# A change to a kernel

A Trainium2 kernel in raw Bass. Each change is traced through the code before it is run; then its result is given, and at the end why.

## The inputs

From the reference program:

~~~python
kernel_name = 'mk_adj_resnorm_d4_adj_r2_87b3a1'
~~~

The reference program's inputs, by name, type and shape:

~~~text
x: float32 [64, 128, 512]
adj: float32 [128, 128]
L0_gnn_bias: float32 [128]
L1_gnn_bias: float32 [512]
L2_gnn_W_lang: float32 [512, 512]
L2_gnn_W_grav: float32 [512, 512]
L2_gnn_W_V: float32 [512, 512]
L2_gnn_W_O: float32 [512, 512]
L2_gnn_gate_logit: float32 []
L2_gnn_log_sigma: float32 []
L3_gnn_bias: float32 [128]
~~~

## The kernel

This version passes the check below. Parts that the changes do not touch are left out, as marked.

~~~python
import concourse.bass as bass
from concourse import mybir
from contextlib import ExitStack, contextmanager
F32 = mybir.dt.float32
F16 = mybir.dt.float16
BF16 = mybir.dt.bfloat16
ALU = mybir.AluOpType
ACT = mybir.ActivationFunctionType
AX_X = mybir.AxisListType.X
ABSMAX = bass.bass_isa.ReduceOp.absmax
RMAX = bass.bass_isa.ReduceOp.max
B, P, N = 64, 128, 512
C = N // P
# ... lines 14 to 24 left out
S_RN = 2.0 ** 14
S_COL = 2.0 ** 15
S_W = 2.0 ** 13
# ... lines 28 to 36 left out
 NSQ_MAX, SX, SAN, F_B, TMP_A, TMP_B, HALF, TMP_C, PLUS_HALF) = range(25)
NSCAL = 25
def need(eng, sem, value):
    if isinstance(value, int) and value <= 0:
        return
    eng.wait_ge(sem, value)
# ... lines 43 to 51 left out
class Step:
    def __init__(self, i, rem, total):
        self.i, self.rem, self.total = i, rem, total
# ... lines 55 to 58 left out
    def slot(self, lag, ring=2):
        return (self.rem - lag) % ring
def pipeline(eng, total, depth, ring, step, ahead=0, special=0):
# ... lines 62 to 72 left out
def spread(t, width):
    return t.rearrange("p (n o) -> p n o", o=1).broadcast_to([t.shape[0], t.shape[1], width])
def chunks(t):
    return [t[:, c, :] for c in range(C)]
def grouped(t, parts=C):
    return t.rearrange("p (a b) -> p a b", a=parts)
class Chip:
    def __init__(self, nc, ctx):
        self.nc, self.ctx = nc, ctx
        self.n = 0
        self.taken = []
        self.X = self.sb(ctx, "x_all", [P, B, N])
        self.ident = self.sb(ctx, "ident", [P, P])
        self.ones = self.sb(ctx, "ones", [P, P])
        self.adj = self.sb(ctx, "adj", [P, P])
        self.sc = self.sb(ctx, "scalars", [P, NSCAL])
        self.wa_h, self.wa_l = (self.sb(ctx, n, [P, P], F16) for n in ("wa_h", "wa_l"))
        self.bias0 = self.sb(ctx, "bias0", [P, 1])
        self.bias3 = self.sb(ctx, "bias3", [P, 1])
        self.idle = {e: nc.alloc_semaphore(name=f"idle_{e}") for e in ("sp", "dve", "pool", "act")}
        self.work = [self.ps(ctx, f"work{i}") for i in range(C)]
        self.rn_rows = nc.dram_tensor("rn_rows", (B, N), F32, kind="Internal").ap()
    def sb(self, ctx, name, shape, dt=F32):
        self.n += 1
        return ctx.enter_context(self.nc.sbuf_tensor(f"{name}_{self.n}", shape, dt))
    def ps(self, ctx, name, shape=(P, N), dt=F32):
        self.n += 1
        return ctx.enter_context(self.nc.psum_tensor(f"{name}_{self.n}", list(shape), dt))
    def sem(self, name):
        self.n += 1
        self.taken.append(self.nc.alloc_semaphore(name=f"{name}_{self.n}"))
        return self.taken[-1]
# ... lines 105 to 112 left out
    def s(self, k):
        return self.sc[:, k:k + 1]
class Chain:
    def __init__(self, eng, sem):
        self.eng, self.sem, self.n = eng, sem, 0
# ... lines 118 to 123 left out
class ColumnScales:
    def __init__(self, k, rows_bank, scale, early, tiles):
        self.k, self.scale = k, scale
        self.rows = slice(0, P)
# ... lines 128 to 130 left out
        self.d, self.root, self.rn = (t[self.rows, :] for t in tiles)
        self.runs = [(tiles[2][rows, :], at) for rows, at in runs]
        self.chain, self.clamped, self.root_r, self.ready, self.stored, self.top = (k.sem(n) for n in (
            "rn_chain", "clamped", "root_ready", "rn_ready", "rn_stored", "nsq_top"))
    def clamp(self, dve):
        k = self.k
        k.nc.vector.tensor_scalar(self.d, self.src, 1.0 / self.scale, 1e-24, ALU.mult, ALU.max).then_inc(self.clamped, 1)
        dve.wait_ge(self.clamped, 1)
        k.nc.vector.tensor_reduce(k.sc[self.rows, NSQ_MAX:NSQ_MAX + 1], self.d, axis=AX_X, op=ALU.max).then_inc(self.top, 1)
    def take_root(self, act):
        act.wait_ge(self.clamped, 1)
        self.k.nc.scalar.activation(self.root, self.d, ACT.Ln).then_inc(self.root_r, 1)
        act.wait_ge(self.root_r, 1)
        self.k.nc.scalar.activation(self.rn, self.root, ACT.Exp, scale=-0.5).then_inc(self.chain, 1)
    def refine(self, dve):
        nc, d, root, rn = self.k.nc, self.d, self.root, self.rn
        dve.wait_ge(self.chain, 1)
        nc.vector.tensor_tensor(root, rn, rn, ALU.mult).then_inc(self.chain, 1)
        dve.wait_ge(self.chain, 2)
        nc.vector.scalar_tensor_tensor(root, d, -0.5 * S_RN, root, ALU.mult, ALU.mult).then_inc(self.chain, 1)
        dve.wait_ge(self.chain, 3)
        nc.vector.scalar_tensor_tensor(rn, root, 1.5 * S_RN, rn, ALU.add, ALU.mult).then_inc(self.ready, 1)
    def store(self, queue):
        queue.wait_ge(self.ready, 1)
        for rows, at in self.runs:
            queue.dma_start(self.k.rn_rows[at], rows).then_inc(self.stored, 16)
    def all_stored(self, eng):
        eng.wait_ge(self.stored, 16 * len(self.runs))
class PhaseScales:
    def __init__(self, k, bank, tiles, quads, row, sums, top_col):
        self.k, self.bank, self.quads, self.row, self.sums, self.top_col = k, bank, quads, row, sums, top_col
        self.d, self.root, self.rn = tiles
        self.chain, self.clamped, self.root_r, self.ready = (k.sem(n) for n in (
            "rn_chain", "clamped", "root_ready", "rn_ready"))
        self.stored = {q: k.sem(f"rn_stored{q}") for q in quads}
    def clamp(self, dve):
        dve.wait_ge(self.sums, 4 * (self.quads[-1] + 1))
        self.k.nc.vector.tensor_scalar(self.d, self.bank[:], 1.0, 1e-24, ALU.mult, ALU.max).then_inc(self.clamped, 1)
    def greatest(self, dve, tops):
        dve.wait_ge(self.clamped, 1)
        self.k.nc.vector.tensor_reduce(self.k.s(self.top_col), self.d, axis=AX_X, op=ALU.max).then_inc(tops, 1)
    def take_root(self, act):
        act.wait_ge(self.clamped, 1)
        self.k.nc.scalar.activation(self.root, self.d, ACT.Ln).then_inc(self.root_r, 1)
        act.wait_ge(self.root_r, 1)
        self.k.nc.scalar.activation(self.rn, self.root, ACT.Exp, scale=-0.5).then_inc(self.chain, 1)
        act.wait_ge(self.chain, 1)
        self.k.nc.scalar.activation(self.root, self.rn, ACT.Square).then_inc(self.chain, 1)
    def refine(self, dve):
        nc, d, root, rn = self.k.nc, self.d, self.root, self.rn
        dve.wait_ge(self.chain, 2)
        nc.vector.scalar_tensor_tensor(root, d, -0.5 * S_RN, root, ALU.mult, ALU.mult).then_inc(self.chain, 1)
        dve.wait_ge(self.chain, 3)
        nc.vector.scalar_tensor_tensor(rn, root, 1.5 * S_RN, rn, ALU.add, ALU.mult).then_inc(self.ready, 1)
    def store(self, queue):
        queue.wait_ge(self.ready, 1)
        for q in self.quads:
# ... lines 188 to 193 stand in the diff
TRIANGLE = C * (C + 1) // 2 * P
class Operand:
    def __init__(self, k, mix, n, name, regions, sum_col):
        self.k, self.name, self.regions, self.sum_col = k, name, regions, sum_col
        self.scale_col, self.inverse_col = {"wl": (W_WL, M_WL), "wg": (W_WG, M_WG), "m": (W_M, M_M)}[name]
        self.hi, self.lo = mix.w[f"{name}_h"], mix.w[f"{name}_l"]
        self.part, self.q, self.half = mix.part[:, n, :], mix.fro[:, n:n + 1], mix.half[:, n:n + 1]
        self.prod, self.sq, self.sum, self.q_in, self.chain, self.scale_r, self.tmp_r, self.hi_r, self.lo_r = (
            k.sem(f"{name}_{n}") for n in ("product", "squares", "square_sum", "norm_in", "scale_chain", "scale_ready",
                                           "scaled", "hi", "lo"))
# ... lines 204 to 207 left out
    def multiply(self, d, left, right):
        for e in range(C):
            last = self.k.nc.tensor.matmul(self.regions[d], left[e][:, d * P:(d + 1) * P], right[e][:, self.cols(d)],
                                           start=(e == 0), stop=(e == C - 1))
        last.then_inc(self.prod, 1)
    def square_source(self, act, source, scratch):
        self.k.nc.scalar.activation(scratch, source, ACT.Square, accum_out=self.part[:, 0:1]).then_inc(self.sq, 1)
    def sum_source(self, pe):
        pe.wait_ge(self.sq, 1)
        self.k.nc.tensor.matmul(self.sum_col, self.k.ones[:], self.part[:, 0:1], start=True, stop=True,
                                skip_group_check=True).then_inc(self.sum, 1)
    def scales_on_vector(self, dve):
        k = self.k
        dve.wait_ge(self.sum, 1)
# ... lines 222 to 224 left out
        k.nc.vector.reciprocal(k.s(self.scale_col), k.s(self.inverse_col)).then_inc(self.chain, 1)
# ... lines 226 to 239 left out
        scale = self.k.s(self.scale_col)
# ... lines 241 to 246 left out
    def hi_of(self, act, ds, done):
        act.wait_ge(self.scale_r, 1)
        act.wait_ge(self.prod, done)
        for d in ds:
            for cs, src, scale in self.scaled_pieces(d):
                last = self.k.nc.scalar.activation(self.at(self.hi, d, cs), src, ACT.Copy, scale=scale)
            last.then_inc(self.hi_r, 1)
    def lo_of(self, dve, ds, done):
        dve.wait_ge(self.hi_r, done)
        for d in ds:
            for cs, src, scale in self.scaled_pieces(d):
                self.k.nc.vector.scalar_tensor_tensor(self.at(self.lo, d, cs), src, scale, self.at(self.hi, d, cs), ALU.mult,
                                                      ALU.subtract).then_inc(self.lo_r, 1)
# ... lines 260 to 274 left out
class MixWeights:
    def __init__(self, k, ctx, w, wl, wg, wv, wo):
# ... lines 277 to 279 left out
        self.win = {}
# ... lines 281 to 288 left out
    def load_value_weights(self, sp, ops):
# ... lines 290 to 292 left out
        for h, half in enumerate(halves):
            sp.dma_start(half.rearrange("p (c n) -> p c n", c=C // 2),
                         self.sources["wv"][h * 2 * P:(h + 1) * 2 * P].rearrange("(c p) n -> p c n", p=P)
                         ).then_inc(self.win["wv"], 16)
    def arrive(self, *names):
        self.win = {n: self.k.sem(f"{n}_in") for n in names}
    def during_load(self, banks, sum_col):
        self.arrive("wl", "wg", "wo", "wv")
        self.lang = Operand(self.k, self, 0, "wl", packed(banks)[0], sum_col)
    def during_topk(self, pair, diag, spare, tp0, tp1):
        regions, _ = packed([diag, spare, tp1])
# ... lines 304 to 308 left out
    def square_source(self, act, name):
        source, col, spare = {"wg": (self.b, 0, self.m.hi), "wo": (self.a, 1, self.m.lo)}[name]
        act.wait_ge(self.win[name], 16 if name == "wg" else 16 * C)
        self.k.nc.scalar.activation(spare[:].bitcast(BF16), source[:], ACT.Square,
                                    accum_out=self.norm_part[:, col:col + 1]).then_inc(self.src_sq, 1)
    def square_value_source(self, act, h):
        act.wait_ge(self.win["wv"], 32)
        spare = (self.grav.hi, self.grav.lo)[h][:, 0:C // 2 * N].bitcast(BF16).rearrange("p (c n) -> p c n", c=C // 2)
        self.k.nc.scalar.activation(spare, self.value_halves[h], ACT.Square,
                                    accum_out=self.norm_part[:, 2 + h:3 + h]).then_inc(self.src_sq, 1)
    def sum_sources(self, pe):
        pe.wait_ge(self.src_sq, C)
        ones, part, cols = self.k.ones, self.norm_part, self.norm_cols
        self.k.nc.tensor.matmul(cols[:, 0:2], ones[:], part[:, 0:2], start=True, stop=True, skip_group_check=True)
        self.k.nc.tensor.matmul(cols[:, 2:3], ones[:], part[:, 2:3], start=False, stop=False, skip_group_check=True)
        self.k.nc.tensor.matmul(cols[:, 2:3], ones[:], part[:, 3:4], start=False, stop=True,
                                skip_group_check=True).then_inc(self.src_sum, 1)
# ... lines 326 to 335 left out
class Similarity:
    R = 4
    def __init__(self, k, layer, banks, buffers, late, ring=4):
        self.k, self.layer, self.late, self.ring = k, layer, late, ring
        self.pair, self.diag = banks
        self.rnb, self.unit, self.hi, self.lo = buffers
        self.rn_in = [k.sem(f"rn_in{r}") for r in range(ring)]
        self.unit_ready, self.hi_ready, self.lo_ready, self.gram_done = (k.sem(n) for n in (
            "unit_ready", "hi_ready", "lo_ready", "gram_done"))
        self.gmax_all, self.top_r, self.top_root, self.weights_r = (k.sem(n) for n in (
            "gmax_all", "top_ready", "top_root", "weights_chain"))
    def load(self, sp, base):
        for r in range(self.R):
            if not isinstance(base, int) or base > 0:
# ... lines 350 to 365 stand in the diff
        dve.wait_ge(self.rn_in[r], (base // self.R + 1) * 16)
        if not start:
            dve.wait_ge(self.hi_ready, b - self.R + 1)
            dve.wait_ge(self.lo_ready, b - self.R + 1)
        self.k.nc.vector.tensor_tensor(self.unit[:, r, :], self.k.X[:, b, :], self.rnb[:, r, :],
                                       ALU.mult).then_inc(self.unit_ready, 1)
    def lo_on_vector(self, dve, base, r, start=False):
        b = base + r
        dve.wait_ge(self.hi_ready, b + 1)
        if not start:
            dve.wait_ge(self.gram_done, b - self.R + 1)
        self.k.nc.vector.tensor_tensor(self.lo[:, r, :], self.unit[:, r, :], self.hi[:, r, :],
                                       ALU.subtract).then_inc(self.lo_ready, 1)
    def units(self, dve, base, start=False):
        for r in range(self.R):
            self.take_unit(dve, base, r, start)
        for r in range(self.R):
            self.lo_on_vector(dve, base, r, start)
    def take_hi(self, act, base, r, start=False):
        b = base + r
        act.wait_ge(self.unit_ready, b + 1)
        if not start:
            act.wait_ge(self.gram_done, b - self.R + 1)
        self.k.nc.scalar.activation(self.hi[:, r, :], self.unit[:, r, :], ACT.Copy).then_inc(self.hi_ready, 1)
    def gram(self, pe, base, r, first=False, final=False):
        nc, hi, lo, pair, diag = self.k.nc, self.hi, self.lo, self.pair, self.diag
        pe.wait_ge(self.lo_ready, base + r + 1)
        pe.wait_ge(self.hi_ready, base + r + 1)
        for i in range(C):
            stat = hi[:, r, i * P:(i + 1) * P]
            nc.tensor.matmul(pair[i][:], stat, lo[:, r, :], start=first, stop=False, skip_group_check=True)
            if i < C - 1:
                nc.tensor.matmul(pair[i][:, (i + 1) * P:], stat, hi[:, r, (i + 1) * P:], start=False,
                                 stop=final, skip_group_check=True)
            last = nc.tensor.matmul(diag[:, i * P:(i + 1) * P], stat, stat, start=(first and i == 0),
                                    stop=final, skip_group_check=True)
# ... lines 402 to 405 left out
    def greatest(self, pool):
        pool.wait_ge(self.late.top, 1)
        pool.partition_all_reduce(self.k.s(NSQ_MAX), self.k.s(NSQ_MAX), P, RMAX).then_inc(self.gmax_all, 1)
    def weights(self, dve, ahead=None):
        k, nc = self.k, self.k.nc
        ch = Chain(dve, self.weights_r)
        dve.wait_ge(self.gmax_all, 1)
        nc.vector.tensor_scalar(k.s(TMP_A), k.s(NSQ_MAX), 1e-30, None, ALU.max).then_inc(self.top_r, 1)
        ch(nc.vector.tensor_scalar(k.wa_h[:], k.adj[:], k.s(W_ADJ), None, ALU.mult))
        ch(nc.vector.scalar_tensor_tensor(k.wa_l[:], k.adj[:], k.s(W_ADJ), k.wa_h[:], ALU.mult, ALU.subtract))
        dve.wait_ge(self.top_root, 1)
        ch(nc.vector.reciprocal(k.s(TMP_A), k.s(TMP_B)))
        ch(nc.vector.tensor_scalar(k.s(SX), k.s(TMP_A), S_COL, None, ALU.mult))
        if ahead:
            ahead.on_vector(k, ch)
# ... lines 421 to 427 stand in the diff
    R, RING = Similarity.R, 5
    pair, diag = k.work, k.ps(ctx_out, "diag")
    x_in = [k.sem(f"x_in{q}") for q in range(CHUNKS)]
    small_in, consts, zeroed = k.sem("small_in"), k.sem("consts_set"), k.sem("ident_zeroed")
# ... lines 432 to 465 stand in the diff
            act.wait_ge(x_in[q], 16)
            need(act, sums, 4 * (q - 1))
            for j in js:
                nc.scalar.activation(squares[q % 2][j], k.X[:, 4 * q + j, :], ACT.Square).then_inc(sq_act, 1)
        def squares_on_vector(dve, q, js):
            dve.wait_ge(x_in[q], 16)
            need(dve, sums, 4 * (q - 1))
            for j in js:
                nc.vector.tensor_tensor(squares[q % 2][j], k.X[:, 4 * q + j, :], k.X[:, 4 * q + j, :],
                                        ALU.mult).then_inc(sq_dve, 1)
        def row_sums(pe, q):
            phase, i = phase_of[q], row_of[q]
            by_dve = 2 * sum(shared <= q for shared in SHARED)
# ... lines 479 to 486 stand in the diff
                                 skip_group_check=True).then_inc(sums, 1)
        with nc.Block() as block:
            @block.sync
            def _(sp):
                column = lambda t: t.rearrange("(p o) -> p o", o=1)
                single = lambda t: t.rearrange("(a b) -> a b", a=1).broadcast_to([P, 1])
                for q in range(CHUNKS):
                    sp.dma_start(k.X[:, 4 * q:4 * (q + 1), :],
                                 x[4 * q:4 * (q + 1)].rearrange("b l n -> l b n")).then_inc(x_in[q], 16)
                    if q == 0:
                        sp.dma_start(k.adj[:], adj).then_inc(small_in, 16)
                        sp.dma_start(k.bias0[:], column(b0)).then_inc(small_in, 16)
                        sp.dma_start(k.bias3[:], column(b3)).then_inc(small_in, 16)
                        sp.dma_start(k.s(GATE), single(gate)).then_inc(small_in, 16)
                        sp.dma_start(k.s(SIG), single(logsig)).then_inc(small_in, 16)
                    if q == 1:
# ... lines 503 to 509 stand in the diff
                pool.wait_ge(zeroed, 1)
                pool.memset(unit_col[:, RUN - 1:RUN], 1.0).then_inc(consts, 1)
                pool.memset(k.ones[:], 1.0).then_inc(consts, 1)
                pool.memset(k.ident[:], 0.0).then_inc(zeroed, 1)
                pool.memset(k.s(HALF), -0.5).then_inc(consts, 1)
                pool.memset(k.s(PLUS_HALF), 0.5).then_inc(consts, 1)
                pool.wait_ge(zeroed, 2)
                pool.affine_select(out=k.ident[:], in_=k.ident[:], compare_op=ALU.not_equal, fill=1.0, base=0,
# ... lines 518 to 529 stand in the diff
                phases[-1].store(pool)
                pool.wait_ge(sums, B)
                mix.load(pool, "wg", mix.b)
# ... lines 533 to 561 stand in the diff
                    if b == 44:
                        act.wait_ge(small_in, 80)
                        nc.scalar.activation(k.s(SIG), k.s(SIG), ACT.Exp, scale=-2.0)
                        nc.scalar.activation(k.s(GATE), k.s(GATE), ACT.Exp, scale=-1.0)
                sim.root_of_greatest(act)
# ... lines 567 to 627 stand in the diff
    nc = k.nc
    ranks_set, copied, tr, simsum, dsum, open_r, masked, rounds, a_ready, ch_s, scale_r = (k.sem(n) for n in (
        "ranks_set", "copied", "transposed", "sim_sum", "diag_added", "open_columns", "masked", "rounds", "a_ready", "chain",
        "column_scale"))
    SIM = 1.0 / (S_RN * S_RN * B)
    st, sd_r, search, cnt_b, bad_in, bad_row, bad_seen, flagged, pick = (k.sem(n) for n in (
        "stats", "deviation", "search", "counts_b", "worst_rows", "worst_in_row", "worst_seen", "flagged", "pick"))
# ... lines 635 to 637 left out
    with ExitStack() as ctx:
        raw, sim = ops.kept, ops.sim
# ... lines 640 to 650 left out
        tp = [ops.degrees, k.ps(ctx, "tp")]
        dr = tp[0]
        if mix:
            mix.during_topk(pair, diag, spare, *tp)
        if ahead:
            ahead.begin(k, spare, pair)
        with nc.Block() as block:
            @block.scalar
            def _(act):
                for i in range(C // 2):
                    nc.scalar.activation(raw[:, i, :], pair[i][:], ACT.Copy, scale=SIM).then_inc(copied, 1)
                def turned_weights(cs):
                    act.wait_ge(mix.woT_d, C)
                    act.wait_ge(mix.src_sq, 2)
                    for c in cs:
                        nc.scalar.activation(mix.a[:, c, :], pair[c][:], ACT.Copy).then_inc(mix.woT_c, 1)
# ... lines 667 to 707 left out
            def _(pe):
                def worst_to_row():
                    pe.wait_ge(bad_in, 1)
                    nc.tensor.matmul(dr[0:1, P:2 * P], worst[:], k.ident[:], start=True, stop=True,
                                     skip_group_check=True).then_inc(bad_row, 1)
# ... lines 713 to 883 left out
def propagate_and_mix_tokens(k, ops, bias, tokens, mix_head):
    nc = k.nc
    (xh_r, xl_r, xw_d, wh_r, wl_r, o_d, t_r, add_r, st_r, ag_r, ag2_r, rs_r, f1_r, f2_r, yh_r, yl_r, m_d, ln2_r) = (
        k.sem(n) for n in (
            "x_hi", "x_lo", "xw_done", "xw_hi", "xw_lo", "out_done", "out_biased", "added", "stats", "moments", "moments2",
            "rstd", "factor1", "shift2", "y_hi", "y_lo", "mix_done", "normed2"))
    ch_s = k.sem("chain")
# ... lines 891 to 893 left out
    an_h, an_l, wa_h, wa_l, kept, sim, dr = ops.an_h, ops.an_l, ops.wa_h, ops.wa_l, ops.kept, ops.sim, ops.degrees
    with ExitStack() as ctx:
        xh, xl = (k.sb(ctx, n, [P, 2, N], F16) for n in ("xh", "xl"))
        wh, wl = (k.sb(ctx, n, [P, 2, N], F16) for n in ("xwh", "xwl"))
# ... lines 898 to 907 left out
        R, depth = 4, 10
        X = k.X
# ... lines 910 to 913 left out
        with nc.Block() as block:
# ... lines 915 to 1088 left out
            def _(pe):
# ... lines 1090 to 1111 left out
                def step(s):
# ... lines 1113 to 1118 left out
                    if s.live(8):
                        b, r = s.at(8), s.slot(8)
                        bank = pm[s.slot(8, R)]
# ... lines 1122 to 1144 left out
def propagate(k, ops, bias, out, ahead):
# ... lines 1146 to 1149 left out
    ch_s = k.sem("chain")
    deg_c, deg_rt, dd_ready, deg_b, an_r, an_all, an_hi, an_lo, an_lp = (k.sem(n) for n in (
        "degree_clamped", "degree_root", "factors_ready", "row_factors", "an_rows", "an_scale", "an_hi", "an_lo", "an_lo_odd"))
    an_h, an_l, wa_h, wa_l, kept, sim, dr = ops.an_h, ops.an_l, ops.wa_h, ops.wa_l, ops.kept, ops.sim, ops.degrees
    stored = [k.sem(f"stored{i}") for i in range(4)]
    with ExitStack() as ctx:
        xh, xl = (k.sb(ctx, n, [P, 2, N], F16) for n in ("xh", "xl"))
        wh, wl = (k.sb(ctx, n, [P, 2, N], F16) for n in ("xwh", "xwl"))
# ... lines 1158 to 1165 left out
        R, depth = 4, 5
        X = k.X
# ... lines 1168 to 1171 left out
        with nc.Block() as block:
# ... lines 1173 to 1308 left out
            def _(pe):
                ahead.project_more(pe, 0)
                def step(s):
                    if isinstance(s.i, int) and s.i == 1:
# ... lines 1313 to 1317 left out
                        for bank in po:
                            nc.tensor.matmul(bank[:], wa_h[:], ahead.hi[:, 0, :], start=True, stop=False,
                                             skip_group_check=True).then_inc(opened, 1)
# ... lines 1321 to 1353 left out
class GraphOperands:
    def __init__(self, k, ctx, homes=None, degrees=None):
        self.an_h, self.an_l = (k.sb(ctx, n, [P, C, N], F16) for n in ("an_h", "an_l"))
        self.wa_h, self.wa_l = k.wa_h, k.wa_l
        self.kept, self.sim = homes or (k.sb(ctx, n, [P, C, N]) for n in ("kept", "sim"))
        self.degrees = degrees or k.ps(ctx, "degrees")
class MixHead:
    def __init__(self, k, ctx, w):
        self.k, self.w = k, w
        self.tl_d, self.tl_h, self.tl_l, self.tg_d = (k.nc.alloc_semaphore(name=n) for n in (
            "tl_done", "tl_hi", "tl_lo", "tg_done"))
        self.xT = k.sb(ctx, "xT0", [P, 2, G, C, P], F16)
        self.tl = k.sb(ctx, "tl", [P, 2, C, N], F16)
        self.homes = (self.xT[:].rearrange("p h j d t -> p (h j d t)").bitcast(F32).rearrange("p (c n) -> p c n", c=C),
                      self.tl[:].rearrange("p h c n -> p (h c n)").bitcast(F32).rearrange("p (c n) -> p c n", c=C))
    def begin(self):
        self.hi_r, self.lo_r, self.landed = (self.k.sem(n) for n in ("head_hi", "head_lo", "head_transposed"))
# ... lines 1371 to 1376 left out
    def transpose(self, sp):
        for h, ready in enumerate((self.hi_r, self.lo_r)):
            sp.wait_ge(ready, G)
            sp.dma_start_transpose(out=self.xT[:, h].rearrange("p j d t -> p (j d) t"),
                                   in_=self.tl[:, h].rearrange("p j n -> p (j n)")).then_inc(self.landed, 16)
        sp.wait_ge(self.landed, 32)
# ... lines 1383 to 1406 left out
class TokenWeights:
    def __init__(self, k, ctx, b1):
# ... lines 1409 to 1415 left out
    def on_vector(self, k, dve, ch, done):
# ... lines 1417 to 1428 left out
        chain = k.sem("b1_chain")
# ... lines 1430 to 1441 left out
        for n, rows in enumerate((slice(32, 64), slice(64, 128), slice(64, 128))):
# ... lines 1443 to 1447 left out
class LastGroup:
    def __init__(self, k, ctx, squares):
        self.k, self.first, self.squares_of = k, B - G, squares
# ... lines 1451 to 1454 left out
        self.bn_r, self.mv_r, self.rs_r, self.ln_r, self.sums, self.pick_r = (k.sem(n) for n in (
            "last_stats", "last_moments", "last_rstd", "last_normed", "last_sums", "last_pick"))
        self.sq_r = {g: k.sem(f"squares_{g}") for g in squares}
# ... lines 1458 to 1495 left out
class EarlyProjections:
    COUNT, MORE = 16, 2
    def __init__(self, k, ctx):
        self.w = k.sb(ctx, "adj_scaled", [P, P])
        self.minus = k.sb(ctx, "minus_ident", [P, P], F16)
    def hold(self, k, ctx):
        self.hi, self.lo = (k.sb(ctx, n, [P, self.COUNT + self.MORE, N], F16) for n in ("early_xwh", "early_xwl"))
    def on_vector(self, k, ch):
        nc = k.nc
        ch(nc.vector.tensor_scalar(k.s(TMP_C), k.s(SX), k.s(W_ADJ), S_EVAC, ALU.mult, ALU.mult))
        ch(nc.vector.tensor_scalar(self.w[:], k.adj[:], k.s(TMP_C), None, ALU.mult))
        ch(nc.vector.tensor_scalar(self.minus[:], k.ident[:], -1.0, None, ALU.mult))
    def begin(self, k, first, banks):
        self.k = k
        self.projected, self.hi_r, self.less_hi, self.lo_r = (k.sem(n) for n in (
            "early_projected", "early_hi", "early_less_hi", "early_lo"))
        self.banks = [first] + [banks[(b - 1) % C] for b in range(1, self.COUNT)]
# ... lines 1513 to 1522 left out
    def subtract_more(self, pe, n):
        pe.wait_ge(self.more_hi, n + 1)
        self.k.nc.tensor.matmul(self.more_banks[n][:], self.minus[:], self.hi[:, self.COUNT + n, :], start=False, stop=True,
                                skip_group_check=True).then_inc(self.more_less, 1)
# ... lines 1527 to 1531 left out
    def project(self, pe, b):
        need(pe, self.lo_r, b - C + 1)
        for c in range(C):
            cs = slice(c * P, (c + 1) * P)
            last = self.k.nc.tensor.matmul(self.banks[b][:, cs], self.k.X[:, b, cs], self.w[:], start=(c == 0), stop=False,
                                           skip_group_check=True)
        last.then_inc(self.projected, 1)
    def subtract(self, pe, b):
        pe.wait_ge(self.hi_r, b + 1)
        self.k.nc.tensor.matmul(self.banks[b][:], self.minus[:], self.hi[:, b, :], start=False, stop=True,
                                skip_group_check=True).then_inc(self.less_hi, 1)
# ... lines 1543 to 1552 left out
    nc, X, idle = k.nc, k.X, k.idle["dve"]
# ... lines 1554 to 1557 left out
     diag_pow, unit_ready, cleared) = (
        k.sem(n) for n in (
            "x_hi", "x_lo", "xT_in", "tg_hi", "tg_lo", "T_l_done",
            "T_g_done", "T_l_copied", "T_g_shifted", "diag_chain", "flipped", "G_l_used", "masked_l", "u_ready",
            "exp_ready", "k_ready", "kT_in", "k_hi", "k_lo", "v_done", "v_hi", "v_lo", "out_done",
            "out_added", "stats", "moments", "rstd", "shift", "normed", "sq_ready", "sq_hi", "sq_lo", "sums_done", "k_chain",
            "mask_ready", "constants", "length_pow", "unit_col_ready", "top_cleared"))
# ... lines 1565 to 1583 left out
        rn = k.sb(ctx, "rnl", [P, G])
# ... lines 1585 to 1590 left out
        R = Similarity.R
        xT_0, xT_1 = (t[:].rearrange("p h j d t -> p (h j d t)").bitcast(F32) for t in xT)
        tl_all = head.tl[:].rearrange("p h c n -> p (h c n)").bitcast(F32)
        squares = [t[:].rearrange("p j n -> p (j n)").bitcast(F32) for t in (sq_hi, sq_lo)]
        late_scales = ColumnScales(k, rows_bank, S_SQ, False, (squares[0][:, 0:N], squares[0][:, N:2 * N], squares[1][:, 0:N]))
        sim = Similarity(k, 3, (work, pgl), (xT_0.rearrange("p (r n) -> p r n", r=R),
                                             tl_all.rearrange("p (r n) -> p r n", r=R), tg_hi, tg_lo), late_scales)
        early = ColumnScales(k, rows_bank, S_SQ, True, [xT_0[:, i * N:(i + 1) * N] for i in range(3)])
        halves = [t[:].rearrange("p c n -> p (c n)").bitcast(F32) for t in (v_hi, v_lo)]
        last = LastGroup(k, ctx, {NG - 2: [xT_1[:, j * N:(j + 1) * N] for j in range(G)],
                                  NG - 1: [halves[j // 2][:, j % 2 * N:(j % 2 + 1) * N] for j in range(G)]})
# ... lines 1602 to 1903 left out
                    def __init__(self, g):
                        self.g, self.run = g, counted(ksm, SMALL, g)
# ... lines 1906 to 2131 left out
                    rows_bank = k.ps(buffers, "rows_bank")
# ... lines 2133 to 2138 left out
            rows_bank, degrees = k.ps(ctx, "rows_bank"), k.ps(ctx, "degrees")
# ... lines 2140 to 2151 left out
def kernel(**inputs):
# ... lines 2153 to 2158 left out
    for name in _INS:
# ... lines 2160 to 2163 left out
        args.append(nc.dram_tensor(f"in_{name}_dram", a.shape, _mybir.dt.from_np(a.dtype), kind="ExternalInput").ap())
    args.append(nc.dram_tensor("out_0_dram", (B, P, N), F32, kind="ExternalOutput").ap())
# ... lines 2166 to 2168 left out
~~~

## The check

Each version is built for the chip and then run in the instruction-level simulator with its race detector on. The run must end, and the outputs must be finite and agree with the reference within bounds. A version can fail by a data race, a semaphore race, a deadlock, NaN or inf, wrong values, a read of memory that it has not written, or a refusal by the build. The simulator fills memory that was never written with NaN and refuses most reads of bytes that still belong to an earlier tile. The race detector takes semaphore waits and drains, with what follows from them, as order. Queue order serves between TensorE's matmuls and transposes, except in the row-tile case below; on another engine it does not order a compute instruction's write after an earlier compute instruction's read, whatever the distance. It also counts as data races, when nothing orders them, two engines on one PSUM bank and 32-partition quadrant, reads included; two matmuls from different row tiles of one tiling mode into one bank and quadrant; and two Pool instructions in which different Q7 cores both read or both write the same 16 partitions, the cores being counted from each operand's start partition. A wait on an engine's compute instruction covers its earlier compute instructions. Most reads of SBUF or PSUM bytes last written under another tensor's name are refused, padding included.

## Change 1, to the kernel above

~~~diff
--- before.py
+++ after.py
@@ -188,6 +188,59 @@
             row = self.row + q - self.quads[0]
             queue.dma_start(self.k.rn_rows[4 * q:4 * q + 4], self.rn[row:row + 3 * BAND + 1:BAND, :]).then_inc(
                 self.stored[q], 16)
+class FirstColumns:
+    def __init__(self, k, sums_bank, rows_bank, sums):
+        self.k, self.bank, self.rows, self.sums = k, sums_bank, rows_bank, sums
+        self.d, self.root, self.rn = (
+            t.bitcast(F32)[:, at:at + 4 * EARLY * C].rearrange("p (b c) -> p b c", c=C)
+            for t, at in ((k.wa_h[:], 0), (k.wa_h[:], 4 * EARLY * C), (k.wa_l[:], 0)))
+        self.clamped, self.root_r, self.exp_r, self.sq_r, self.half_r, self.ready, self.rows_r = (k.sem(n) for n in (
+            "first_clamped", "first_root", "first_exp", "first_squared", "first_half", "first_ready", "first_rows"))
+    def of(self, t, q):
+        return t[:, 4 * q:4 * q + 4, :].rearrange("p j c -> p (j c)")
+    def add(self, pe, q, squares):
+        need(pe, self.clamped, q)
+        for j in range(4):
+            for c in range(C):
+                at = (4 * q + j) * C + c
+                last = self.k.nc.tensor.matmul(self.bank[:, at:at + 1], squares[j][:, c * P:(c + 1) * P], self.k.ones[:, 0:1],
+                                               start=True, stop=True, skip_group_check=True)
+            last.then_inc(self.sums, 1)
+    def clamp(self, dve, q):
+        dve.wait_ge(self.sums, 4 * (q + 1))
+        self.k.nc.vector.tensor_scalar(self.of(self.d, q), self.bank[:, 4 * q * C:4 * (q + 1) * C], 1.0, 1e-24, ALU.mult,
+                                       ALU.max).then_inc(self.clamped, 1)
+    def take_root(self, act, q):
+        nc, d, root, rn = self.k.nc, self.of(self.d, q), self.of(self.root, q), self.of(self.rn, q)
+        act.wait_ge(self.clamped, q + 1)
+        nc.scalar.activation(root, d, ACT.Ln).then_inc(self.root_r, 1)
+        act.wait_ge(self.root_r, q + 1)
+        nc.scalar.activation(rn, root, ACT.Exp, scale=-0.5).then_inc(self.exp_r, 1)
+        act.wait_ge(self.exp_r, q + 1)
+        nc.scalar.activation(root, rn, ACT.Square).then_inc(self.sq_r, 1)
+    def refine(self, dve, q):
+        nc, d, root, rn = self.k.nc, self.of(self.d, q), self.of(self.root, q), self.of(self.rn, q)
+        dve.wait_ge(self.sq_r, q + 1)
+        nc.vector.scalar_tensor_tensor(root, d, -0.5 * S_RN, root, ALU.mult, ALU.mult).then_inc(self.half_r, 1)
+        dve.wait_ge(self.half_r, q + 1)
+        nc.vector.scalar_tensor_tensor(rn, root, 1.5 * S_RN, rn, ALU.add, ALU.mult).then_inc(self.ready, 1)
+    def spread(self, pe, b, sim):
+        pe.wait_ge(self.ready, b // 4 + 1)
+        need(pe, sim.unit_ready, b)
+        for c in range(C):
+            last = self.k.nc.tensor.transpose(self.rows[:, c * P:(c + 1) * P], self.rn[:, b, c:c + 1].broadcast_to([P, P]),
+                                              self.k.ident[:])
+        last.then_inc(self.rows_r, 1)
+    def unit(self, dve, b, sim):
+        r = b % sim.R
+        dve.wait_ge(self.rows_r, b + 1)
+        need(dve, sim.hi_ready, b - sim.R + 1)
+        need(dve, sim.lo_ready, b - sim.R + 1)
+        self.k.nc.vector.tensor_tensor(sim.unit[:, r, :], self.k.X[:, b, :], self.rows[:], ALU.mult).then_inc(sim.unit_ready, 1)
+    def greatest(self, dve, tops):
+        dve.wait_ge(self.clamped, EARLY)
+        self.k.nc.vector.tensor_reduce(self.k.s(TMP_B), self.d.rearrange("p j c -> p (j c)"), axis=AX_X,
+                                       op=ALU.max).then_inc(tops, 1)
 def triangle(d, cs):
     at = sum(N - r * P for r in range(d)) - d * P
     return slice(at + cs.start, at + cs.stop)
@@ -350,16 +403,17 @@
                 settle(sp, self.unit_ready, base + r - self.R + 1, self.k.idle["sp"])
             row = B - self.R - base + r
             sp.dma_start(self.rnb[:, r, :], self.k.rn_rows[row].partition_broadcast(P)).then_inc(self.rn_in[r], 16)
-    def spread_row(self, queue, b, stored, landed):
+    def spread_row(self, queue, n, b, stored, landed):
         queue.wait_ge(stored, 16)
-        need(queue, self.unit_ready, b - self.ring + 1)
-        queue.dma_start(self.rnb[b % self.ring], self.k.rn_rows[b].partition_broadcast(P)).then_inc(landed[b % self.ring], 16)
-    def unit_of(self, dve, b, landed, nth):
+        if n >= self.ring:
+            queue.wait_ge(self.unit_ready, b - self.ring + 1)
+        queue.dma_start(self.rnb[n % self.ring], self.k.rn_rows[b].partition_broadcast(P)).then_inc(landed[n % self.ring], 16)
+    def unit_of(self, dve, n, b, landed, nth):
         r = b % self.R
-        dve.wait_ge(landed[b % self.ring], nth * 16)
+        dve.wait_ge(landed[n % self.ring], nth * 16)
         need(dve, self.hi_ready, b - self.R + 1)
         need(dve, self.lo_ready, b - self.R + 1)
-        self.k.nc.vector.tensor_tensor(self.unit[:, r, :], self.k.X[:, b, :], self.rnb[b % self.ring],
+        self.k.nc.vector.tensor_tensor(self.unit[:, r, :], self.k.X[:, b, :], self.rnb[n % self.ring],
                                        ALU.mult).then_inc(self.unit_ready, 1)
     def take_unit(self, dve, base, r, start=False):
         b = base + r
@@ -421,7 +475,9 @@
     def root_of_greatest(self, act):
         act.wait_ge(self.top_r, 1)
         self.k.nc.scalar.activation(self.k.s(TMP_B), self.k.s(TMP_A), ACT.Sqrt).then_inc(self.top_root, 1)
-PHASES = (1, 2, 2, 3, 3, 2, 3)
+EARLY = 2
+PHASES = (1, 2, 2, 3, 3, 3)
+BANK_OF = (0, 0, 1, 0, 1, 0)
 CHUNKS = B // 4
 def load_and_compare(k, ctx_out, x, adj, b0, b3, gate, logsig, mix, rows_bank, ops, tokens):
     nc = k.nc
@@ -432,34 +488,42 @@
     mx, mxall, chain, tops = k.sem("adj_max"), k.sem("adj_max_all"), k.sem("dve_chain"), k.sem("greatest_lengths")
     tokens.ident_r = consts
     sq_act, sq_dve, sums, b1_in, w2_r = (k.sem(n) for n in ("sq_on_act", "sq_on_dve", "sums", "b1_in", "w2_ready"))
-    SHARED = (0, 2)
-    ROW_SUMS_BEFORE = {2: 4, 5: 5, 7: 6, 11: 7, 14: 8, 18: 9, 22: 10, 25: 11, 29: 12, 33: 13, 36: 14, 39: 15}
-    SQUARES_BEFORE = {1: 4, 2: 4, 3: 5, 4: 5, 5: 6, 6: 6, 9: 7, 10: 7, 12: 8, 13: 8, 16: 9, 17: 9, 20: 10, 21: 10, 23: 11, 24: 11,
-                      27: 12, 28: 12, 31: 13, 32: 13, 34: 14, 35: 14, 37: 15, 38: 15}
-    CLAMP_BEFORE = {5: 2, 15: 3, 26: 4, 33: 5, 43: 6}
-    REFINE_BEFORE = {7: 2, 17: 3, 28: 4, 35: 5, 45: 6}
-    STORE_BEFORE = {4: 1, 9: 2, 18: 3, 30: 4}
+    SHARED = (0,)
+    ROW_SUMS_BEFORE = {3: 2, 5: 3, 7: 4, 9: 5, 11: 6, 12: 7, 14: 8, 16: 9, 19: 10, 22: 11, 25: 12, 28: 13, 31: 14, 34: 15}
+    SQUARES_BEFORE = {3: (2, 2), 4: (3,), 5: (3,), 6: (4,), 7: (4,), 8: (5,), 9: (5, 6), 10: (6, 7), 11: (7,), 12: (8,), 13: (8,),
+                      14: (9,), 15: (9,), 17: (10,), 18: (10,), 20: (11,), 21: (11,), 23: (12,), 24: (12,), 26: (13,),
+                      27: (13,), 29: (14,), 30: (14,), 32: (15,), 33: (15,)}
+    CLAMP_BEFORE = {5: 0, 8: 1, 13: 2, 18: 3, 27: 4, 36: 5}
+    REFINE_BEFORE = {6: 0, 9: 1, 15: 2, 20: 3, 29: 4, 38: 5}
+    STORE_BEFORE = {8: 0, 10: 1, 16: 2, 21: 3, 30: 4}
     BY_POOL = 36
-    LAG = 2
+    FIRST = 4 * EARLY
     with ExitStack() as ctx:
         late_rows = k.sb(ctx, "late_rows", [P, 2, N])
         fifth = k.sb(ctx, "fifth_row", [P, N])
         unit_col = k.sb(ctx, "unit_col", [P, RUN - 1 + BAND])
         hi, lo = (k.sb(ctx, n, [P, R, N], F16) for n in ("unit_hi", "unit_lo"))
-        mix.during_load(pair[1:4], ops.degrees[:, 0:1])
+        spare = ops.degrees
+        mix.during_load([spare] * 3, spare[:, N - 1:N])
+        mix.lang.regions = [spare[:], spare[:, 0:N - P], spare[:, 0:N - 2 * P], spare[:, N - P:N]]
         halves = [mix.w[n][:].rearrange("p c n -> p (c n)").bitcast(F32) for n in ("m_h", "m_l")]
         squares = [[mix.b[:, j, :] for j in range(4)], [halves[j // 2][:, j % 2 * N:(j % 2 + 1) * N] for j in range(4)]]
         h0, h1, l0, l1 = scratch_tiles(ops)
         tiles = [(h0, h1, l0), (l1, late_rows[:, 0, :], late_rows[:, 1, :])]
-        banks = [rows_bank, k.ps(ctx, "rows_bank_odd")]
-        phases, phase_of, row_of, used = [], {}, {}, [0, 0]
+        odd = k.ps(ctx, "rows_bank_odd")
+        banks = [rows_bank, odd]
+        phases, phase_of, row_of, used, cleared_by = [], {}, {}, [0, 0], {}
         for p, n in enumerate(PHASES):
-            quads = range(sum(PHASES[:p]), sum(PHASES[:p + 1]))
-            phases.append(PhaseScales(k, banks[p % 2], tiles[p % 2], quads, used[p % 2], sums,
-                                      NSQ_MAX if p % 2 == 0 else TMP_C))
+            quads = range(EARLY + sum(PHASES[:p]), EARLY + sum(PHASES[:p + 1]))
+            side = BANK_OF[p]
+            before = [i for i in range(p) if BANK_OF[i] == side]
+            phases.append(PhaseScales(k, banks[side], tiles[p % 2], quads, used[side], sums,
+                                      NSQ_MAX if side == 0 else TMP_C))
+            cleared_by[quads[0]] = phases[before[-1]] if before else None
             for q in quads:
-                phase_of[q], row_of[q] = phases[p], used[p % 2] + q - quads[0]
-            used[p % 2] += n
+                phase_of[q], row_of[q] = phases[p], used[side] + q - quads[0]
+            used[side] += n
+        first = FirstColumns(k, spare, odd, sums)
         sim = Similarity(k, 0, (pair, diag), ([ops.sim[:, r, :] for r in range(4)] + [fifth[:]], ops.kept, hi, lo), None, RING)
         by_sync = [k.sem(f"rn_by_sync{r}") for r in range(RING)]
         def squares_on_act(act, q, js):
@@ -479,8 +543,10 @@
             pe.wait_ge(sq_act, 4 * (q + 1) - by_dve)
             if q in SHARED:
                 pe.wait_ge(sq_dve, by_dve)
-            if q == phase.quads[0] and i > 0:
-                pe.wait_ge(phases[phases.index(phase) - 2].clamped, 1)
+            if cleared_by.get(q):
+                pe.wait_ge(cleared_by[q].clamped, 1)
+            if phase is phases[2] and q == phase.quads[0]:
+                pe.wait_ge(sim.unit_ready, FIRST)
             for j in range(4):
                 nc.tensor.matmul(phase.bank[j * BAND:(j + 1) * BAND, :], unit_col[:, RUN - 1 - i:RUN - 1 - i + BAND],
                                  squares[q % 2][j], start=(i == 0), stop=(q == phase.quads[-1]),
@@ -503,7 +569,7 @@
                         mix.load(sp, "wl", mix.a)
                         sp.dma_start(tokens.b1b[:], tokens.b1.partition_broadcast(P)).then_inc(b1_in, 16)
                 for b in range(BY_POOL, B):
-                    sim.spread_row(sp, b, phase_of[b // 4].stored[b // 4], by_sync)
+                    sim.spread_row(sp, b - FIRST, b, phase_of[b // 4].stored[b // 4], by_sync)
             @block.gpsimd
             def _(pool):
                 pool.memset(unit_col[:], 0.0).then_inc(zeroed, 1)
@@ -518,12 +584,10 @@
                                    pattern=[[-1, P]], channel_multiplier=1).then_inc(consts, 1)
                 pool.wait_ge(mx, 1)
                 pool.partition_all_reduce(k.s(M_ADJ), k.s(M_ADJ), P, ABSMAX).then_inc(mxall, 1)
-                phases[0].store(pool)
-                for b in range(BY_POOL):
+                for b in range(FIRST, BY_POOL):
                     if b in STORE_BEFORE:
                         phases[STORE_BEFORE[b]].store(pool)
-                    sim.spread_row(pool, b, phase_of[b // 4].stored[b // 4], sim.rn_in)
-                phases[-2].store(pool)
+                    sim.spread_row(pool, b - FIRST, b, phase_of[b // 4].stored[b // 4], sim.rn_in)
                 pool.wait_ge(mix.lang.prod, C)
                 for c in range(C):
                     mix.load_rows(pool, "wo", mix.a, c)
@@ -533,29 +597,32 @@
                 for phase in phases:
                     for q in phase.quads:
                         pool.wait_ge(phase.stored[q], 16)
-                pool.wait_ge(tops, 3)
+                pool.wait_ge(tops, 5)
                 mix.load_value_weights(pool, ops)
                 pool.partition_all_reduce(k.s(NSQ_MAX), k.s(NSQ_MAX), P, RMAX).then_inc(sim.gmax_all, 1)
             @block.scalar
             def _(act):
                 k.load_tables(act, LN_AND_EXP)
                 squares_on_act(act, 0, range(2))
-                phases[0].take_root(act)
+                first.take_root(act, 0)
                 squares_on_act(act, 1, range(4))
-                act.wait_ge(mix.win["wl"], 16)
-                mix.lang.square_source(act, mix.a[:], lo[:].bitcast(BF16))
-                squares_on_act(act, 2, range(2))
-                mix.lang.hi_of(act, (0,), 1)
-                phases[1].take_root(act)
-                squares_on_act(act, 3, range(4))
-                mix.lang.hi_of(act, (1, 3), 3)
-                mix.lang.hi_of(act, (2,), 4)
                 made = {q: 0 for q in range(CHUNKS)}
                 for b in range(B):
-                    if b in SQUARES_BEFORE:
-                        q = SQUARES_BEFORE[b]
+                    if b == 1:
+                        first.take_root(act, 1)
+                    if b == 2:
+                        act.wait_ge(mix.win["wl"], 16)
+                        mix.lang.square_source(act, mix.a[:], ops.sim[:].rearrange("p c n -> p (c n)")[:, 0:2 * N].bitcast(BF16)
+                                               .rearrange("p (c n) -> p c n", c=C))
+                    for q in SQUARES_BEFORE.get(b, ()):
                         squares_on_act(act, q, range(made[q], made[q] + 2))
                         made[q] += 2
+                    if b == 5:
+                        mix.lang.hi_of(act, (0,), 1)
+                    if b == 8:
+                        mix.lang.hi_of(act, (1, 3), 3)
+                    if b == 10:
+                        mix.lang.hi_of(act, (2,), 4)
                     if b in CLAMP_BEFORE:
                         phases[CLAMP_BEFORE[b]].take_root(act)
                     sim.take_hi(act, b - b % R, b % R, b < R)
@@ -567,61 +634,88 @@
             @block.tensor
             def _(pe):
                 pe.wait_ge(consts, 5)
-                row_sums(pe, 0)
-                pe.wait_ge(mix.win["wl"], 16)
-                mix.lang.multiply(0, chunks(mix.a), chunks(mix.a))
-                mix.lang.sum_source(pe)
-                row_sums(pe, 1)
-                row_sums(pe, 2)
-                for d in (1, 3, 2):
-                    mix.lang.multiply(d, chunks(mix.a), chunks(mix.a))
-                row_sums(pe, 3)
+                pe.wait_ge(sq_act, 2)
+                pe.wait_ge(sq_dve, 2)
+                first.add(pe, 0, squares[0])
+                first.spread(pe, 0, sim)
+                first.spread(pe, 1, sim)
+                pe.wait_ge(sq_act, 6)
+                first.add(pe, 1, squares[1])
                 for b in range(B):
+                    if b + 2 < FIRST:
+                        first.spread(pe, b + 2, sim)
+                    if b == 3:
+                        pe.wait_ge(first.clamped, EARLY)
+                        mix.lang.sum_source(pe)
                     if b in ROW_SUMS_BEFORE:
                         row_sums(pe, ROW_SUMS_BEFORE[b])
-                    if b == 0:
-                        pe.wait_ge(mix.lang.lo_r, 2 * C - 1)
+                    if b == 4:
+                        pe.wait_ge(mix.lang.chain, 1)
+                        mix.lang.multiply(0, chunks(mix.a), chunks(mix.a))
+                    if b == 6:
+                        pe.wait_ge(mix.lang.lo_r, 2)
+                        for d in (1, 3):
+                            mix.lang.multiply(d, chunks(mix.a), chunks(mix.a))
+                    if b == 8:
+                        pe.wait_ge(mix.lang.lo_r, 5)
+                        mix.lang.multiply(2, chunks(mix.a), chunks(mix.a))
                     sim.gram(pe, b - b % R, b % R, b == 0, b == B - 1)
             @block.vector
             def _(dve):
                 ch = Chain(dve, chain)
                 def unit(b):
-                    if b < BY_POOL:
-                        sim.unit_of(dve, b, sim.rn_in, b // RING + 1)
+                    if b < FIRST:
+                        first.unit(dve, b, sim)
+                    elif b < BY_POOL:
+                        sim.unit_of(dve, b - FIRST, b, sim.rn_in, (b - FIRST) // RING + 1)
                     else:
-                        sim.unit_of(dve, b, by_sync, (b - BY_POOL) // RING + 1)
+                        sim.unit_of(dve, b - FIRST, b, by_sync, by_pool_before(b) + 1)
+                def by_pool_before(b):
+                    return sum((i - FIRST) % RING == (b - FIRST) % RING for i in range(BY_POOL, b))
+                def low(b):
+                    sim.lo_on_vector(dve, b - b % R, b % R, b < R)
                 squares_on_vector(dve, 0, range(2, 4))
                 dve.wait_ge(small_in, 80)
                 nc.vector.tensor_reduce(k.s(M_ADJ), k.adj[:], axis=AX_X, op=ALU.max,
                                         apply_absolute_value=True).then_inc(mx, 1)
-                phases[0].clamp(dve)
-                phases[0].refine(dve)
-                dve.wait_ge(mxall, 1)
-                ch(nc.vector.tensor_scalar(k.s(M_ADJ), k.s(M_ADJ), 1e-18, 1.0 / S_W, ALU.max, ALU.mult))
-                ch(nc.vector.reciprocal(k.s(W_ADJ), k.s(M_ADJ)))
-                tokens.on_vector(k, dve, ch, w2_r)
-                squares_on_vector(dve, 2, range(2, 4))
-                mix.lang.scales_on_vector(dve)
-                phases[1].clamp(dve)
-                mix.lang.lo_of(dve, (0,), 1)
-                phases[1].refine(dve)
-                unit(0)
-                unit(1)
-                mix.lang.lo_of(dve, (1, 3), 3)
-                mix.lang.lo_of(dve, (2,), 4)
-                for b in range(LAG, B + LAG):
+                first.clamp(dve, 0)
+                first.refine(dve, 0)
+                for b in range(B + 2):
+                    if b == 2:
+                        first.clamp(dve, 1)
+                    if b == 4:
+                        first.refine(dve, 1)
+                    if b == 5:
+                        mix.lang.scales_on_vector(dve)
                     if b in CLAMP_BEFORE:
                         phases[CLAMP_BEFORE[b]].clamp(dve)
                     if b in REFINE_BEFORE:
                         phases[REFINE_BEFORE[b]].refine(dve)
+                    if b == 6:
+                        mix.lang.lo_of(dve, (0,), 1)
+                    if b == 9:
+                        mix.lang.lo_of(dve, (1, 3), 3)
+                    if b == 11:
+                        mix.lang.lo_of(dve, (2,), 4)
+                    if b == 24:
+                        dve.wait_ge(mxall, 1)
+                        ch(nc.vector.tensor_scalar(k.s(M_ADJ), k.s(M_ADJ), 1e-18, 1.0 / S_W, ALU.max, ALU.mult))
+                        ch(nc.vector.reciprocal(k.s(W_ADJ), k.s(M_ADJ)))
+                        tokens.on_vector(k, dve, ch, w2_r)
                     if b == 50:
                         phases[-2].greatest(dve, tops)
                         phases[-1].greatest(dve, tops)
-                        dve.wait_ge(tops, 2)
+                        first.greatest(dve, tops)
+                        dve.wait_ge(tops, 3)
                         nc.vector.tensor_tensor(k.s(NSQ_MAX), k.s(NSQ_MAX), k.s(TMP_C), ALU.max).then_inc(tops, 1)
+                        dve.wait_ge(tops, 4)
+                        nc.vector.tensor_tensor(k.s(NSQ_MAX), k.s(NSQ_MAX), k.s(TMP_B), ALU.max).then_inc(tops, 1)
                     if b < B:
                         unit(b)
-                    sim.lo_on_vector(dve, b - LAG - (b - LAG) % R, (b - LAG) % R, b - LAG < R)
+                    if 1 <= b <= FIRST:
+                        low(b - 1)
+                    if b > FIRST + 1:
+                        low(b - 2)
                 sim.weights(dve)
     return pair, diag, lambda pool: tokens.on_pool(k, pool, w2_r, b1_in)
 def neighbours(k, pair, diag, spare, ops, mix, ahead, token_bias=None):
~~~

### Trace

1. The hunks, in the diff's order.
 - `FirstColumns` is added: d and root lie in `k.wa_h`, rn in `k.wa_l` (bitcast F32), sums in `spare`, spread rows in the odd bank; seven semaphores.
 - `spread_row` and `unit_of` take a ring index `n = b - 8`.
 - `PHASES` becomes (1,2,2,3,3,3) after `EARLY = 2`, and `BANK_OF` picks the bank.
 - The tables, `spare`, `lang.regions`, `cleared_by` and the `row_sums` waits change.
 - Pool, ACT, PE and DVE streams are reordered; `LAG` goes; `tops` reaches 5.

2. Shapes of `FirstColumns`. An F16 [P,128] tile is 64 F32 per partition. `4 * EARLY * C` is 32, so d is 0:32, root 32:64, and rn 0:32 of `wa_l`, each viewed [P,8,4]. `add` puts `squares.T @ ones` in one PSUM column per (batch, chunk), with no accumulation, so clearing the bank's bits each time loses nothing. The transpose of `rn[:, b, c:c+1].broadcast_to([P, P])` gives each partition the 128 column factors. Operands are legal: PE reads SBUF and writes PSUM. `pe.wait_ge(consts, 5)` stands before ones and ident are used.

3. Startup. `add(0)` gives sums 4, DVE clamps (clamped 1), ACT gives `sq_r` 1, DVE gives `ready` 1. `spread(0)` leads to unit 0; `spread(1)` waits for unit_ready 1. `add(1)` waits clamped 1, so PE does not write `spare` during the clamp's read. `take_root(1)` at ACT b=1 needs clamped 2, at DVE b=2, which needs only units 0 and 1 and `low(0)`; `take_hi(0)` has already run. No cycle.

4. Is `spare` shared safely by `lang`? PE waits `first.clamped, EARLY` before `sum_source`, and `lang.chain` 1 before `multiply(0)`. The first scale instructions are left out, so which read of the sum chain 1 covers is not visible. The old total of `2 * C - 1` = 7 lo increments fits 2, 2, 2 and 1 pieces, so waits 2 and 5 match region 0 and then regions 1 and 3. Region widths 512, 384, 256 and 128 fit; regions 1 and 3 are disjoint. Each overwrite follows lo, and lo follows hi.

5. Could the new ordering deadlock? PE reaches b only after `low(b-1)`, which past b=8 is in DVE trip b+1.
 - Trip 5: `scales_on_vector` needs PE b=3, whose `spread(5)` needs unit 4, done in DVE trip 4.
 - Trip 9: lo of (1,3) needs ACT b=8, which needs prod 3 from PE b=6.
 - Trip 10: ACT's squares of q=7 need sums 24 from PE b=9, after gram 8, from `low(8)` in DVE trip 10. `unit(10)` needs phase 1 stored first; its refine is in DVE trip 9.
 - Trip 13: phase 2's clamp needs sums 28, from PE b=11, freed by DVE trip 12.
 - Trips 18, 27 and 36 need sums 40, 52 and 64 from PE b=16, 25 and 34.
 Lows number 8 + 56 = 64. No cycle.

6. Banks. Side 0 holds phases 0, 1, 3 and 5 (9 rows); side 1 holds phases 2 and 4 (5 rows). `cleared_by` delays each write until the previous clamp. Phase 2's first write to the odd bank waits unit_ready 8, so all reads of the spread rows are finished. No bank conflict appears.

7. Is ACT's scratch in `ops.sim` ordered with ring slots 0 and 1, which are first filled without a unit wait? That DMA waits phase 0 stored; phase 0 ready depends on ACT's `take_root` at b=5, after the scratch write at b=2. This closes. Ring counts agree: b=36 is n=28, slot 3, waiting for unit 31, and `by_pool_before` starts at 0 there.

8. Phase tiles are reused two phases later: `tiles[p % 2]`. The store DMA reads rn, and the later phase's ACT `Exp` writes rn. Which wait orders write after read?
 - Phase 2 (clamp trip 13) after phase 0 (q=2): unit 8 has waited on a row DMA issued after stored[2]. Ordered.
 - Phase 3 (trip 18) after phase 1 (q=3,4): unit 16 covers q=4.
 - Phase 4 (trip 27) after phase 2 (q=5,6): unit 24 covers q=6.
 - Phase 5 (trip 36) after phase 3 (q=7,8,9): q=9 is rows 36 to 39. In DVE trip 36 `phases[CLAMP_BEFORE[b]].clamp(dve)` precedes `unit(b)`, so only unit 35, that is q=8, is covered.

9. Search for another path. ACT at b=36 runs `take_root` before `take_hi(36)` and, up to the `Exp`, waits only on `clamped` and `root_r`. Pool's row loop stops at row 35 and waits stored[7] and stored[8]. Stored[9] is first waited on by SP in `spread_row(36)`, whose landing reaches DVE only in `unit(36)`, after the clamp. Pool's final loop over `phase.stored` comes after phase 5's store. PE's sums do not depend on it. Therefore the DMA's read of `late_rows[:, 1, :]` for q=9 and ACT's write of the whole tile are unordered by semaphores.

10. Does Pool's queue order help? The store of q=9 is issued at Pool b=21, before later row DMAs that DVE does wait for. The Trainium skill says nothing orders DMAs across the 16 engines and that the author's ordering is the completion semaphore; a later descriptor implies an earlier finished read only within one engine's queue. The check counts semaphore waits and drains. Before the change the same reuse closed: the clamp at 43 reused q=8 to 10, with row 40 already waited for.

11. The rest. `tops` counts three reductions and two maxima, each waited for; phases 5 and 4 hold the final banks. `weights` overwrites `wa_h` after `tops` 3 and the consumers' waits. The adjacency work at b=24 comes before `weights`.

12. The only fault found is the missing order between phase 3's last store and phase 5's `Exp` into the same rn tile. It is absent on every schedule, though in time the store is long finished, so values would be right. The forecast is a data race, with the doubt that the detector may let a later DMA on the same queue cover the earlier store.

Verdict before the run: it fails with a data race (chance of passing: 30 in 100).

### Result

The version passed the check. It also gave the right result on a Trainium2 chip.

## Why change 1 passed

A near version deadlocked:

~~~text
DeadlockException: Deadlock detected!
simulate(): machine quiescent with 24 timeline(s) still parked — deadlock:
  core 0 I-1709: parked on SemWait { wait: SyncWait { sync_type: semaphore, id: 200, ant_name: Some("hi_ready_141"), wait_mode: sem_ge_imm, wait_value: Some(1), wait_reg: None }, receive_overhead_ns: 7 }
  core 0 I-175: parked on SemWait { wait: SyncWait { sync_type: semaphore, id: 152, ant_name: Some("rn_ready_93"), wait_mode: sem_ge_imm, wait_value: Some(1), wait_reg: None }, receive_overhead_ns: 8 }
[cut]
~~~

From that version to this one:

~~~diff
--- before.py
+++ after.py
@@ -607,7 +607,8 @@
                 first.take_root(act, 0)
                 squares_on_act(act, 1, range(4))
-                first.take_root(act, 1)
                 made = {q: 0 for q in range(CHUNKS)}
                 for b in range(B):
+                    if b == 1:
+                        first.take_root(act, 1)
                     if b == 2:
                         act.wait_ge(mix.win["wl"], 16)
@@ -685,4 +686,5 @@
                     if b == 4:
                         first.refine(dve, 1)
+                    if b == 5:
                         mix.lang.scales_on_vector(dve)
                     if b in CLAMP_BEFORE:
~~~

The startup is where it breaks most easily. `greatest` is not involved; the near version's cycle is between `take_root`, `take_hi`, `low` and `clamp`. ACT's `first.take_root(act, 1)` waits for `clamped` 2. DVE gives that in trip 2, after trip 1's `low(0)`, which waits for `hi_ready` 1 from `take_hi(0)`. The line `if b == 1:` puts the root after `take_hi(0)`. The near version took it before the loop: the message's park on `hi_ready_141` at 1 is `low(0)`, the first wait on that semaphore that DVE meets, while PE's `gram` waits for `lo_ready` first; the one on `rn_ready_93` is likely Pool's first `store`, downstream.

The second differing line, `if b == 5:`, also matters. `scales_on_vector` waits for the sum that PE makes at b = 3, after `first.spread(pe, 5, sim)`, which needs unit 4. In DVE trip 4 that unit comes later, a second cycle; no run shows it alone.

The tile that phase 5 takes over from phase 3 also holds. Pool issues the q = 9 store at b = 21, before row 35, on one queue. `unit(35)` waits for row 35, and `take_hi(35)` carries that to ACT before phase 5's `Exp`. By the Trainium skill's DMA page, a later descriptor's completion on an engine's queue means the earlier one has finished reading. The row DMA, whose slowest dimension is 128 on both sides (the source row is broadcast), uses all 16 engines.

The trace in hindsight. Steps 9, 10 and 12 went wrong. Step 9 rightly finds that no wait on `stored[9]` precedes phase 5's `Exp`, then concludes that the read and write "are unordered by semaphores". That assumes only the store's own semaphore can order its read.

Step 10 states the deciding rule, that a later descriptor implies an earlier finished read "only within one engine's queue", and sets it aside because nothing orders DMAs across the 16 engines. It did not count the later DMA's engines. The row DMA into 128 partitions spans all 16, so its full 16 covers whichever engines the store used. The printed order shows it: `STORE_BEFORE` has 21: 3, `for b in range(FIRST, BY_POOL)` issues row 35 afterwards, and `dve.wait_ge(landed[n % self.ring], nth * 16)` waits for it. Only a write after that read is at issue, which this rule covers.

Step 12's "absent on every schedule" falls with it. Steps 3 and 5 correctly close both cycles of the near version.

To carry over. When a retimed schedule reuses a tile that a DMA store reads, look beyond the store's own semaphore for a waited-on later DMA of the same queue that spans all 16 engines: it shows the earlier read finished. When a startup is interleaved, also place each engine's wait against the trip that feeds it.
